# A change to a kernel

A Trainium2 kernel in raw Bass. Each change is traced through the code before it is run; then its result is given, and at the end why.

## The inputs

From the reference program:

~~~python
kernel_name = 'mk_gnn_preln_d2_gnn_r8_e1ab3c'
~~~

The reference program's inputs, by name, type and shape:

~~~text
x: float32 [12500, 32]
src: int32 [200000]
dst: int32 [200000]
edge_attr_16: float32 [200000, 16]
L0_gnn_Wf1: float32 [80, 64]
L0_gnn_bf1: float32 [64]
L0_gnn_Wf2: float32 [64, 64]
L0_gnn_bf2: float32 [64]
L0_gnn_Wn1: float32 [64, 64]
L0_gnn_bn1: float32 [64]
L0_gnn_Wn2: float32 [64, 32]
L0_gnn_bn2: float32 [32]
~~~

## The kernel

This version passes the check below. Parts that the changes do not touch are left out, as marked.

~~~python
from contextlib import ExitStack
import concourse.bass as bass
from concourse import mybir
P = 128
F32 = mybir.dt.float32
BF16 = mybir.dt.bfloat16
I32 = mybir.dt.int32
U32 = mybir.dt.uint32
ALU = mybir.AluOpType
ACT = mybir.ActivationFunctionType
AX = mybir.AxisListType.X
N, D, E, EA, HID = 12500, 32, 200000, 16, 64
NB = -(-N // P)
U = 4
R = 4
NBP = -(-(NB + 1) // (2 * U)) * 2 * U
NG = NBP // U
W = U * R
NI = -(-(-(-E // P) + NB) // W)
J = NI * W
EP = (-(-E // P) + W) * P
NP, NC = 125, E // 125
REC = HID + 3
ACC = HID + 1
FAR = 32768
BIG = float(1 << 22)
JC = J // 4
DA, DB, HC = 13, 8, 800
EA_PARTS = 8
H3 = 3 * D
SW = 4
TW = -(-(-(-E // P)) // W)
RING = 16
RG = 8 * W
NTW = TW
assert NI % 8 == 0 and NTW % 8 == 2 and RG >= NB - 1 + 3 * U
assert E % 125 == 0 and JC <= 512 and J % 4 == 0 and NI % SW == 0 and TW < NI - SW and EP >= TW * W * P and EP // P - W < TW * W
class Chain:
    def __init__(self, eng, sem, tick=None):
        self.eng, self.sem, self.n, self.base, self.tick = eng, sem, 0, 0, tick
    def link(self, ins):
        self.n += 1
        ins.then_inc(self.sem, 1)
        return self.n
    def wait(self, mark=None):
        self.eng.wait_ge(self.sem, self.base + (self.n if mark is None else mark))
        if self.tick is not None:
            self.eng.sem_inc(self.tick, 1)
    def step(self, ins):
        self.link(ins)
        self.wait()
def bcast(ap, n):
    return ap.unsqueeze(2).broadcast_to([ap.shape[0], ap.shape[1], n])
def bcast_mid(ap, n):
    return ap.unsqueeze(1).broadcast_to([ap.shape[0], n, ap.shape[1]])
def build(nc, x, sd, ea, w12_in, w3_in, wf2e_in, wn1_in, bn1_in, wn2_in, bn2_in, out):
    with ExitStack() as ctx:
        def sb(name, shape, dt=F32):
            return ctx.enter_context(nc.sbuf_tensor(name, shape, dt))
        def sem(name):
            return ctx.enter_context(nc.semaphore(name))
        def sems(name, n):
            return [sem(f"{name}{i}") for i in range(n)]
        def dram(name, shape, dt=F32):
            return nc.dram_tensor(name, shape, dt).ap()
        by_d_sd = dram("by_d_sd", [EP, 2], I32)
        by_d_ea = dram("by_d_ea", [EA, EP])
# ... lines 68 to 70 left out
        records = dram("records", [EP, REC])
# ... lines 72 to 77 left out
        before = sb("before", [P, P])
# ... lines 79 to 86 left out
        pick_i = sb("pick_i", [DA * 8, DA, DB], I32)
        pick = sb("pick", [DA * 8, DA, DB])
        hprod = sb("hprod", [DA * 8, DB, 8])
        hsum = sb("hsum", [DA * 8, DB])
        hexp = sb("hexp", [DA * 8, DA, DB])
        ncol = sb("ncol", [NB, 1])
        tail_sd = sb("tail_sd", [P, 2], I32)
        tail_rec = sb("tail_rec", [P, REC])
        w12 = sb("w12", [P, U, P])
        w3 = sb("w3", [H3 + 1 + EA, P])
        wf2e = sb("wf2e", [ACC, HID])
        wf2T = sb("wf2T", [HID, ACC])
        wflow = sb("wflow", [ACC, 2, 2 * HID])
# ... lines 100 to 108 left out
        LN_ = NBP * D
# ... lines 110 to 125 left out
        nat = raw[:, :, :].rearrange("p k j -> p (k j)")[0:NP, 0:2 * NC].rearrange("p (c k) -> p c k", k=2)
# ... lines 127 to 130 left out
        A_, B_ = DA * HC // 2, DB * HC // 2
# ... lines 132 to 153 left out
        row_next = sb("row_next", [NP, 2], I32)
# ... lines 155 to 210 left out
        fb_posi = fb_work[:, P + 3 * EA + 2:P + 3 * EA + 3].bitcast(I32)
        fb_pos, fb_dst = fb_work[:, P + 3 * EA + 3:P + 3 * EA + 4], fb_work[:, P + 3 * EA + 4:P + 3 * EA + 5]
        fb_own, fb_own2, fb_own3, fb_own4 = sem("fb_own"), sem("fb_own2"), sem("fb_own3"), sem("fb_own4")
        fb_io, fb_row_in = sem("fb_io"), sem("fb_row_in")
        pb = [ctx.enter_context(nc.psum_tensor(f"bank{i}", [P, 512], F32)) for i in range(8)]
        x_in, w_in, nat_in = sem("x_in"), sem("w_in"), sem("nat_in")
        by_d_copied, ea_copied = sem("by_d_copied"), sem("ea_copied")
        tails_set = sem("tails_set")
        consts = sem("consts")
        pool_own, dve_own, act_own = sem("pool_own"), sem("dve_own"), sem("act_own")
        rearranged = sem("rearranged")
        var_ready, std_ready, h_ready = sem("var_ready"), sem("std_ready"), sem("h_ready")
        hs_ready, hsT_ready, hT_ready, tab_ready = sem("hs_ready"), sem("hsT_ready"), sem("hT_ready"), sem("tab_ready")
        t2s_ready, t2_written = sem("t2s_ready"), sems("t2_written", 2)
        r1_ready, r2_ready, hi_ready, mid_ready, lo_ready = sem("r1_ready"), sem("r2_ready"), sem("hi_ready"), sem("mid_ready"), sem("lo_ready")
        ones_set = sem("ones_set")
        ld_nat, gs_ready = sems("ld_nat", 8), sem("gs_ready")
        hd_ps, cmb_ready, ohd32_ready = sem("hd_ps"), sem("cmb_ready"), sem("ohd32_ready")
        b1_ready = sem("b1_ready")
        hot_ready, hist_ps, hexp_ready, ncol_ps, ncol_ready = sem("hot_ready"), sem("hist_ps"), sem("hexp_ready"), sem("ncol_ps"), sem("ncol_ready")
        first_in, lt_ready, row_ps, row_ready, rows_in = sem("first_in"), sem("lt_ready"), sem("row_ps"), sem("row_ready"), sem("rows_in")
        start_ready = sem("start_ready")
# ... lines 233 to 258 left out
        N_FULL = N // P
        N_TAIL = N - N_FULL * P
        def four(eng, row, j0, top):
            return nc.values_load_multi_w_load_instructions(
                row[0:1, bass.ds(j0, U)], engines=[eng.engine], min_val=0, max_val=top,
                skip_runtime_bounds_check_because="the schedule clamps it to this range")[1]
        def window_of(eng, row, j0, top):
            return nc.values_load_multi_w_load_instructions(
                row[0:1, bass.ds(j0, W)], engines=[eng.engine], min_val=0, max_val=top,
                skip_runtime_bounds_check_because="the schedule clamps it to this range")[1]
        def rounds(eng, body):
            body(0, True, False)
            with eng.Fori(1, NI - 1) as i:
                body(i, False, False)
            body(NI - 1, False, True)
        def rounds_of(eng, n, body):
            body(0, True, False)
            with eng.Fori(1, n - 1) as i:
                body(i, False, False)
            body(n - 1, False, True)
        def span(eng, a, b, body):
            if b - a == 1:
                body(a, False, False)
            else:
                with eng.Fori(a, b) as i:
                    body(i, False, False)
        def ea_part(c):
            n = E // EA_PARTS
            return tuple(t[:, c * n:(c + 1) * n].rearrange("f (a e) -> f a e", e=125) for t in (by_d_ea, ea))
        @block.sync
        def _(sp):
            sp.dma_start(xs[:, 0:NB, :], x.rearrange("p (b f) -> p b f", f=D)).then_inc(x_in, 16)
            sp.dma_start(nat[:, :, :], sd.rearrange("(p c) k -> p c k", p=NP)).then_inc(nat_in, 16)
            sp.dma_start(row_next[0:NP - 1, :], sd.rearrange("(p c) k -> p c k", p=NP)[1:NP, 0, :]).then_inc(nat_in, 16)
            for to, of in ((w12[:, :, :].rearrange("p u c -> p (u c)"), w12_in), (w3[:, :], w3_in), (wf2e[:, :], wf2e_in), (wn1[:, :], wn1_in),
                           (bn1c[:, :], bn1_in), (wn2[:, :, :].rearrange("p k f -> p (k f)"), wn2_in), (bn2r[:, :], bn2_in)):
                sp.dma_start(to, of).then_inc(w_in, 16)
            sp.wait_ge(tails_set, 1)
            sp.dma_start(by_d_sd[0:E, :].rearrange("(p c) f -> p (c f)", p=1600),
                         sd.rearrange("(p c) f -> p (c f)", p=1600)).then_inc(by_d_copied, 16)
            for to, of in ((by_d_sd, tail_sd[:, :]), (records, tail_rec[:, :])):
                sp.dma_start(to[E:EP - W * P, :], of[0:EP - W * P - E, :]).then_inc(by_d_copied, 16)
                sp.dma_start(to[EP - W * P:EP, :].rearrange("(t p) f -> p t f", p=P), bcast_mid(of, W)).then_inc(by_d_copied, 16)
            to, of = ea_part(0)
            sp.dma_start(to, of).then_inc(ea_copied, 16)
            sp.dma_start(by_d_ea[:, E:EP].rearrange("f (t c) -> f t c", c=HID),
                         bcast_mid(tail_rec[0:EA, 0:HID], (EP - E) // HID)).then_inc(ea_copied, 16)
            def store_t2(i, first, last):
                for k in range(2):
                    sp.wait_ge(t2s_ready, i * 2 + k + 1)
                    sp.dma_start(t2_rows[bass.ds((i * 2 + k) * (U * P), U * P), :].rearrange("(u p) f -> p u f", p=P),
                                 t2s[:, k, :, :]).then_inc(t2_written[k], 16)
            rounds_of(sp, NG // 2, store_t2)
            sp.wait_ge(sched_done, 1)
            sp.wait_ge(rearranged, 1)
            sp.wait_ge(by_d_copied, 16 * 5)
            sp.wait_ge(ea_copied, 16 * 2)
            def load_sources(i, m):
                sp.dma_start(sidx[:, m, :, :], by_d_sd[bass.ds(i * (W * P), W * P), :].rearrange("(t p) k -> p t k", p=P)).then_inc(ld_nat[m], 16)
            def load_edges(i, m, first, sources):
                if sources:
                    load_sources(i + 1, (m + 1) % 8)
                for r in range(R):
                    at = four(sp, e0[1], i * W + r * U, EP - W * P)
                    if not first:
                        sp.wait_ge(relu_ready, i * R + r + 1 - R)
                    for u in range(U):
                        sp.dma_start(rec_i[:, r, u, :], by_d_sd[bass.ds(at[u], P), :]).then_inc(ld_sd[r], 16)
                    for u in range(U):
                        sp.dma_start(cmb[H3 + 1:H3 + 1 + EA, r, u, :], by_d_ea[:, bass.ds(at[u], P)]).then_inc(ld_ea[r], 16)
            load_sources(0, 0)
            for k in range(2):
                sp.wait_ge(t2_written[k], 16 * (NG // 2))
            for m in range(8):
                load_edges(m, m, m == 0, True)
            sp.wait_ge(ea_copied, 16 * (EA_PARTS + 1))
            with sp.Fori(1, NTW // 8) as s:
                for m in range(8):
                    load_edges(s * 8 + m, m, False, True)
            for m in range(8):
                load_edges(NTW // 8 * 8 + m, m, False, m < NTW % 8 - 1)
            sp.wait_ge(sched_done, 2)
            for r in range(R):
                sp.wait_ge(sct[r], 16 * U * NI)
            def load_records(i, first, last):
                for w in range(SW):
                    at = nc.values_load_multi_w_load_instructions(
                        window[0:1, bass.ds(i * SW + w, 1)], engines=[sp.engine], min_val=0, max_val=EP - W * P,
                        skip_runtime_bounds_check_because="the schedule clamps it to this range")[1][0]
                    if not first:
                        sp.wait_ge(ssum_ready, (i * SW + w + 1) * R - SW * R)
                    sp.dma_start(srec[w], records[bass.ds(at, W * P), :].rearrange("(t p) c -> p t c", p=P)).then_inc(ld_srec[w], 16)
            rounds_of(sp, NI // SW, load_records)
            sp.wait_ge(h2_ready, 1)
            sp.dma_start(h2_rows.rearrange("(b p) f -> p b f", p=P), h[:, :, :]).then_inc(h2_written, 16)
            def load_dst(i, first, windows=SW):
                for w in range(windows):
                    if not first:
                        sp.wait_ge(gh[w], 16 * W * i)
                    sp.dma_start(didx[:, w, :, :], records[bass.ds((i * SW + w) * (W * P), W * P), HID + 1:REC].bitcast(I32)
                                 .rearrange("(t p) c -> p t c", p=P)).then_inc(ld_didx[w], 16)
# ... lines 360 to 366 left out
            sp.wait_ge(y_out, 32)
            sp.wait_ge(h2_written, 16)
            for k in range(2):
                sp.wait_ge(t2_written[k], 16 * (NG // 2))
        FB_STEPS = 15
        def rearrange_edges(pool):
            sd_cols = sd.rearrange("(p c) k -> p c k", p=NP)
            ea_cols = ea.rearrange("f (p c) -> p f c", p=NP)
            last_at = pool.to_reg(EA * EP - 1)
            last_row = pool.to_reg(E - 1)
            ea_flat = by_d_ea.rearrange("f (e o) -> (f e) o", o=1)
            own = Chain(pool, fb_own)
            own.link(nc.gpsimd.memset(fb_cum, 0.0))
            own.link(nc.gpsimd.memset(fb_pT[:, 0:1], 0.0))
# ... lines 381 to 385 left out
            def count_below(c):
                cc = Chain(pool, fb_own2, pool_tick)
                cc.base = c * 3
                pool.dma_start(fb_sd, sd_cols[:, bass.ds(c, 1), :].rearrange("p a k -> p (a k)")).then_inc(fb_row_in, 16)
                pool.wait_ge(fb_row_in, 16 * (c + 1))
                pool.sem_inc(pool_tick, 1)
                cc.step(nc.gpsimd.tensor_copy(fb_dst, fb_sd[:, 1:2]))
                cc.step(nc.gpsimd.tensor_scalar(fb_lt[:, :], thr_row[0:NP, :], fb_dst[:, 0:1], None, ALU.is_gt))
                cc.step(nc.gpsimd.tensor_tensor(fb_cum, fb_cum, fb_lt[:, :], ALU.add))
# ... lines 395 to 401 left out
            def prefix_rows(p):
                c = Chain(pool, fb_own3, pool_tick)
                c.base = p
                c.step(nc.gpsimd.tensor_tensor(fb_pT[:, bass.ds(p + 1, 1)], fb_pT[:, bass.ds(p, 1)], fb_cT[:, bass.ds(p, 1)], ALU.add))
# ... lines 406 to 409 left out
            def prefix_blocks(b):
                c = Chain(pool, fb_own4, pool_tick)
                c.base = b
                c.step(nc.gpsimd.tensor_tensor(fb_brow[:, bass.ds(b + 1, 1)], fb_brow[:, bass.ds(b, 1)], fb_trow[:, bass.ds(b, 1)], ALU.add))
# ... lines 414 to 423 left out
            def column(c):
                own = Chain(pool, fb_own, pool_tick)
                own.base = c * FB_STEPS + fixed
                pool.dma_start(fb_sd[:, :], sd_cols[:, bass.ds(c, 1), :].rearrange("p a k -> p (a k)")).then_inc(fb_ld, 16)
                pool.dma_start(fb_ea[:, :], ea_cols[:, :, bass.ds(c, 1)].rearrange("p f a -> p (f a)")).then_inc(fb_ld, 16)
                pool.wait_ge(fb_ld, 32 * (c + 1))
                pool.sem_inc(pool_tick, 1)
# ... lines 431 to 443 left out
                nc.gpsimd.indirect_dma_start(
                    out=by_d_sd, out_offset=bass.IndirectOffsetOnAxis(ap=fb_posi[:, :].bitcast(U32), axis=0),
                    in_=fb_sd[:, :], in_offset=None, bounds_check=last_row, oob_is_err=False).then_inc(fb_sc[EA // 2], 16)
                for f in range(EA):
                    nc.gpsimd.indirect_dma_start(
                        out=ea_flat, out_offset=bass.IndirectOffsetOnAxis(ap=fb_epos[:, f:f + 1].bitcast(U32), axis=0),
                        in_=fb_ea[:, f:f + 1], in_offset=None, bounds_check=last_at, oob_is_err=False).then_inc(fb_sc[f // 2], 16)
                for f in range(EA // 2):
                    pool.wait_ge(fb_sc[f], 32 * (c + 1))
                    pool.sem_inc(pool_tick, 1)
                pool.wait_ge(fb_sc[EA // 2], 16 * (c + 1))
                pool.sem_inc(pool_tick, 1)
            with pool.Fori(0, NC) as c:
                column(c)
        @block.gpsimd
        def _(pool):
            nc.gpsimd.memset(xs[:, NB:NBP, :], 0.0)
            nc.gpsimd.memset(tail_rec[:, 0:HID + 1], 0.0)
            nc.gpsimd.memset(wflow[:, :, :], 0.0)
            nc.gpsimd.memset(tail_sd[:, 0:1], 0)
            nc.gpsimd.memset(tail_sd[:, 1:2], FAR)
            nc.gpsimd.memset(tail_rec[:, HID + 1:HID + 2].bitcast(I32), FAR)
            nc.gpsimd.memset(tail_rec[:, HID + 2:HID + 3].bitcast(I32), 0).then_inc(tails_set, 1)
            own = Chain(pool, pool_own)
            nc.gpsimd.iota(iota128[:, :], [[1, P]], base=0, channel_multiplier=0, allow_small_or_imprecise_dtypes=True)
            nc.gpsimd.iota(iota_h[:, :], [[1, P]], base=0, channel_multiplier=0, allow_small_or_imprecise_dtypes=True)
            nc.gpsimd.iota(iota_blk1[:, :], [[1, NB]], base=1, channel_multiplier=0, allow_small_or_imprecise_dtypes=True)
# ... lines 471 to 479 left out
            for m, op in ((before, ALU.is_gt), (upto, ALU.is_ge), (ident, ALU.is_equal), (ident_h, ALU.is_equal), (before_h, ALU.is_gt)):
                ins = nc.gpsimd.affine_select(out=m[:, :], in_=ones[:, :], compare_op=op, fill=0.0, base=0,
                                              pattern=[[1, P]], channel_multiplier=-1)
            ins.then_inc(consts, 1)
            pool.wait_ge(viol_ready, 1)
            pool.dma_start(viol_row[:, :], viol[:, 2:3]).then_inc(viol_in, 16)
            pool.wait_ge(by_d_copied, 16 * 5)
            pool.wait_ge(flag_ready, 1)
            unsorted_edges = pool.value_load(flag[0:1, 0:1], min_val=0, max_val=1 << 20)
            with pool.If(unsorted_edges > 0):
                pool.wait_ge(ea_copied, 16 * 2)
                with nc.allow_non_contiguous_dma(reason="small"):
                    rearrange_edges(pool)
            with pool.Else():
                pool.sem_inc(pool_tick, 1)
            nc.gpsimd.memset(rec[:, :, :, HID:HID + 1], 1.0).then_inc(rearranged, 1)
            with nc.allow_non_contiguous_dma(reason="one index of each row"):
                pool.dma_start(first_i[:, :], by_d_sd[0:E, :].rearrange("(p c) k -> p c k", p=NP)[:, 0, 1:2]).then_inc(first_in, 16)
            pool.wait_ge(row_ready, 1)
            nc.gpsimd.indirect_dma_start(
                out=rows, out_offset=None, in_=by_d_sd[0:E, :].rearrange("(p c) k -> p (c k)", p=NP),
                in_offset=bass.IndirectOffsetOnAxis(ap=row_i[:, :].bitcast(U32), axis=0)).then_inc(rows_in, 16)
            for k in range(2):
                pool.wait_ge(t2_written[k], 16 * (NG // 2))
# ... lines 504 to 508 left out
            def gather_t2(s, m, r):
                if r == 0:
                    pool.wait_ge(ld_nat[m], 16 * (s + 1))
                    pool.sem_inc(pool_tick, 1)
                for u in range(U):
                    nc.gpsimd.indirect_dma_start(
                        out=ring[:, m * W + r * U + u, :], out_offset=None, in_=t2_rows,
                        in_offset=bass.IndirectOffsetOnAxis(ap=sidx[:, m, r * U + u, 0:1].bitcast(U32), axis=0)).then_inc(gat[r], 16)
            def scatter_records(i, r):
                pool.wait_ge(pos_ready, i * R + r + 1)
                pool.sem_inc(pool_tick, 1)
                pool.wait_ge(relu_ready, i * R + r + 1)
                pool.sem_inc(pool_tick, 1)
                for u in range(U):
                    nc.gpsimd.indirect_dma_start(
                        out=records, out_offset=bass.IndirectOffsetOnAxis(ap=pos[:, r, u:u + 1].bitcast(U32), axis=0),
                        in_=rec[:, r, u, :], in_offset=None, bounds_check=end, oob_is_err=False).then_inc(sct[r], 16)
            def edges(s, gathers):
                for m in range(8):
                    for r in range(R):
                        m2, r2 = m + (r + 2) // R, (r + 2) % R
                        if m2 < gathers:
                            gather_t2(s + m2 // 8, m2 % 8, r2)
                        scatter_records(s * 8 + m, r)
# ... lines 533 to 539 left out
            pool.wait_ge(sum_ready, NI * R)
            def src_one_hots(i, first, last):
                for w in range(SW):
                    pool.wait_ge(src_rows_ready, i * SW + w + 1)
# ... lines 544 to 558 left out
            def gather_h2(i, first, windows=RING):
                for w in range(windows):
                    k = w % SW
                    pool.wait_ge(ld_didx[k], 16 * (i * (RING // SW) + w // SW + 1))
                    pool.sem_inc(pool_tick, 1)
                    if not first:
                        pool.wait_ge(nsum_ready, R * (i * RING + w - RING + behind))
                        pool.sem_inc(pool_tick, 1)
                    for t in range(W):
                        nc.gpsimd.indirect_dma_start(
                            out=h2g[:, w * W + t, :], out_offset=None, in_=h2_rows,
                            in_offset=bass.IndirectOffsetOnAxis(ap=didx[:, k, t, 1:2].bitcast(U32), axis=0)).then_inc(gh[k], 16)
            gather_h2(0, True)
            with pool.Fori(1, TW // RING) as i:
                gather_h2(i, False)
            gather_h2(TW // RING, False, TW % RING)
        @block.scalar
        def _(act):
            act.wait_ge(wf2T_ps, 1)
            nc.scalar.activation(wf2T[:, :], pb[6][0:HID, 0:ACC], ACT.Copy).then_inc(wf2T_ready, 1)
            act.wait_ge(wflow_ps, 1)
            for k in range(2):
                ins = nc.scalar.activation(wflow[:, k, k * HID:(k + 1) * HID], pb[6][0:ACC, 0:HID], ACT.Copy)
            ins.then_inc(wflow_ready, 1)
            act.wait_ge(var_ready, 1)
            nc.scalar.activation(stat[:, 1, :], stat[:, 1, :], ACT.Sqrt).then_inc(std_ready, 1)
            for c in range(1, EA_PARTS):
                to, of = ea_part(c)
                act.dma_start(to, of).then_inc(ea_copied, 16)
            act.wait_ge(h_ready, 1)
            def stage_h(i, k, first):
                if not first:
                    act.wait_ge(hsT_ready, i * 2 + k - 1)
                    act.sem_inc(act_tick, 1)
                nc.scalar.activation(hs[:, k, :].rearrange("p (u f) -> p u f", u=U), h[:, bass.ds((i * 2 + k) * U, U), :], ACT.Copy).then_inc(hs_ready, 1)
            def tables(i, first, last):
                for k in range(2):
                    act.wait_ge(hsT_ready, i * 2 + k + 1)
# ... lines 597 to 618 left out
            def transposed(i, r):
                v = i * R + r + 1
                act.wait_ge(tp_ready, v)
                nc.scalar.activation(oht_h[:, r % 2, :, :].rearrange("p u n -> p (u n)"), oht_ps, ACT.Copy).then_inc(oht_ready, 1)
            def expanded(i, r):
                v = i * R + r + 1
                act.wait_ge(hd_ps, v)
                act.sem_inc(act_tick, 1)
                nc.scalar.activation(cmb[0:H3, r, :, :].rearrange("p u n -> p (u n)"), pb[1][0:H3, :], ACT.Copy).then_inc(cmb_ready, 1)
                act.wait_ge(ohd_ready, v)
                act.sem_inc(act_tick, 1)
                nc.scalar.activation(ohd[:, r % 2, :, :], ohd_h[:, r % 2, :, :], ACT.Copy).then_inc(ohd32_ready, 1)
            def hidden(i, r, first):
                v = i * R + r + 1
                act.wait_ge(pre_ready, v)
                pre = pb[2][:, :].rearrange("p (u c) -> p u c", u=U)
                if not (first and r == 0):
                    act.wait_ge(sum_ready, v - 1)
                nc.scalar.activation(rf[:, :, 0:HID], pre[:, :, 0:HID], ACT.Relu)
                if not first:
                    act.wait_ge(sct[r], 16 * U * i)
                    act.sem_inc(act_tick, 1)
                nc.scalar.copy(rec[:, r, :, HID + 1:REC].bitcast(I32), rec_i[:, r, :, :])
                nc.scalar.activation(rec[:, r, :, 0:HID], pre[:, :, HID:P], ACT.Relu).then_inc(relu_ready, 1)
            def edges(i, first, last):
                for r in range(R):
                    hidden(i, r, first)
                    if r < R - 1:
                        expanded(i, r + 1)
                    elif not last:
                        expanded(i + 1, 0)
                    if r < R - 2:
                        transposed(i, r + 2)
                    elif not last:
                        transposed(i + 1, r + 2 - R)
            transposed(0, 0)
            expanded(0, 0)
            transposed(0, 1)
            rounds(act, edges)
            def record_indices(i, first, last):
                for w in range(SW):
                    act.wait_ge(ld_srec[w], 16 * (i + 1))
                    act.sem_inc(act_tick, 1)
                    for r in range(R):
                        j0 = (i * SW + w) * W + r * U
                        at = four(act, e0[0], j0, W - 1)
                        for u in range(U):
                            ins = nc.scalar.copy(pairs[:, bass.ds(j0 + u, 1), :].rearrange("p a k -> p (a k)"),
                                                 srec[w][:, bass.ds(at[u], 1), HID + 1:REC].bitcast(I32).rearrange("p a k -> p (a k)"))
                        ins.then_inc(pair_ready, 1)
            rounds_of(act, NI // SW, record_indices)
            def nodes(i, first, last):
                for k in range(2):
                    act.wait_ge(accT_ps, i * 2 + k + 1)
                    nc.scalar.activation(accT[:, k, :], pb[k][0:ACC, :], ACT.Copy).then_inc(accT_ready, 1)
                act.wait_ge(node_ps, i + 1)
                nc.scalar.activation(nodeT, pb[2][:, :], ACT.Relu, bias=bn1c[:, :]).then_inc(node_ready, 1)
# ... lines 676 to 679 left out
        def _(pe):
            def histogram(m):
                pe.wait_ge(hot_ready, m + 1)
                for g in range(HC // 8):
                    ins = nc.tensor.matmul(pb[7][0:DA * 8, 0:DB * 8], hot_a[m][:, g, :, :].rearrange("p a k -> p (a k)"), hot_b[m][:, :, g * 8:(g + 1) * 8],
                                           start=m == 0 and g == 0, stop=m == 1 and g == HC // 8 - 1)
                ins.then_inc(hist_ps, 1)
            pe.wait_ge(consts, 1)
            pe.wait_ge(w_in, 16 * N_W)
            nc.tensor.transpose(pb[6][0:HID, 0:ACC], wf2e[:, :], ident[0:ACC, 0:ACC]).then_inc(wf2T_ps, 1)
            pe.wait_ge(wf2T_ready, 1)
            nc.tensor.matmul(pb[6][0:ACC, 0:HID], wf2T[:, :], wn1[:, :], start=True, stop=True).then_inc(wflow_ps, 1)
            pe.wait_ge(wflow_ready, 1)
            def transpose_h(i, k):
                pe.wait_ge(hs_ready, i * 2 + k + 1)
                nc.tensor.transpose(pb[k][:, 0:P], hs[:, k, :], ident[:, :]).then_inc(hsT_ready, 1)
            def tables(i, first, last):
                for k in range(2):
                    if not first:
                        pe.wait_ge(t2s_ready, i * 2 + k - 1)
                        pe.sem_inc(pe_tick, 1)
                    pe.wait_ge(hT_ready, i * 2 + k + 1)
                    for u in range(U):
                        ins = nc.tensor.matmul(pb[2 + k][:, u * P:(u + 1) * P], hT[:, k, :], w12[:, u, :], start=True, stop=True)
                    ins.then_inc(tab_ready, 1)
                if not last:
                    for k in range(2):
                        transpose_h(i + 1, k)
            def tile_counts(k):
                n = 1 - k
                pe.wait_ge(tiles_ready, n + 1)
                nc.tensor.matmul(pb[7][0:NB, 482:483], upto[0:NB, 0:NB], tile_col[:, 3:4], start=True, stop=True).then_inc(tend_ready, 1)
            def schedule(k, c):
                n = 1 - k
                w = n * (J // JC) + c
                if c == 0:
                    pe.wait_ge(ge_ready, n + 1)
                if w > 0:
                    pe.wait_ge(sched_read, w)
                cols = ge[:, c * JC:(c + 1) * JC]
                nc.tensor.matmul(pb[6][:, 0:JC], c128[:, :], cols, start=True, stop=True)
                nc.tensor.matmul(pb[7][0:1, HCOL:HCOL + JC], slack_h[:, k:k + 1], cols, start=True, stop=True).then_inc(sched_ps, 1)
# ... lines 722 to 754 left out
            def transposes(i, r):
                v = i * R + r + 1
                pe.wait_ge(ohd_ready, v)
                pe.sem_inc(pe_tick, 1)
                for u in range(U):
                    ins = nc.tensor.transpose(oht_ps[:, u * P:(u + 1) * P], ohd_h[:, r % 2, u, :], ident_h[:, :])
                ins.then_inc(tp_ready, 1)
            def expand(i, r, very_first=False):
                v = i * R + r + 1
                at = four(pe, blk[1], i * W + r * U, NB)
                if not very_first:
                    pe.wait_ge(cmb_ready, v - 1)
                    pe.sem_inc(pe_tick, 1)
                pe.wait_ge(oht_ready, v)
                pe.sem_inc(pe_tick, 1)
                for u in range(U):
                    ins = nc.tensor.matmul(pb[1][0:H3, u * P:(u + 1) * P], h3[:, bass.ds(at[u], 1), :].rearrange("p a c -> p (a c)"), oht_h[:, r % 2, u, :],
                                           start=True, stop=True)
                ins.then_inc(hd_ps, 1)
            def hidden(i, r, gathered):
                v = i * R + r + 1
                at = four(pe, gs_row, i * W + r * U, RG - 1)
                if gathered:
                    pe.wait_ge(gat[r], 16 * U * (i + 1))
                    pe.sem_inc(pe_tick, 1)
                pe.wait_ge(ld_ea[r], 16 * U * (i + 1))
                pe.sem_inc(pe_tick, 1)
                pe.wait_ge(cmb_ready, v)
                pe.sem_inc(pe_tick, 1)
                for u in range(U):
                    p = pb[2][:, u * P:(u + 1) * P]
                    nc.tensor.matmul(p, ident[:, :], ring[:, bass.ds(at[u], 1), :].rearrange("p a c -> p (a c)"), start=True, stop=False)
                    ins = nc.tensor.matmul(p, cmb[:, r, u, :], w3[:, :], start=False, stop=True)
                ins.then_inc(pre_ready, 1)
            def counts(i, r, first):
                v = i * R + r + 1
                o = ohs[:, r % 2, :, :]
                if not (first and r == 0):
                    pe.wait_ge(q_read, v - 1)
                    pe.sem_inc(pe_tick, 1)
                pe.wait_ge(ohs_ready, v)
                nc.tensor.matmul(q[:, 0:U, :], before_h[:, :], o, start=True, stop=False)
                nc.tensor.matmul(q[:, U, :], ones_h[:, :], o[:, 0, :], start=False, stop=False)
                nc.tensor.matmul(q[:, 1:U, :], ones_h[:, :], bcast_mid(o[:, 0, :], U - 1), start=False, stop=False)
                for c in range(1, U):
                    ins = nc.tensor.matmul(q[:, c + 1:U + 1, :], ones_h[:, :], bcast_mid(o[:, c, :], U - c), start=False, stop=c == U - 1)
                ins.then_inc(q_ready, 1)
            def sums(i, r, first):
                v = i * R + r + 1
                if not (first and r == 0):
                    pe.wait_ge(acc_done, v - 1)
                    pe.sem_inc(pe_tick, 1)
                pe.wait_ge(relu_ready, v)
                pe.sem_inc(pe_tick, 1)
                pe.wait_ge(ohd32_ready, v)
                for u in range(U):
                    ins = nc.tensor.matmul(pb[3][:, u * ACC:(u + 1) * ACC], ohd[:, r % 2, u, :], rf[:, u, :], start=True, stop=True)
                ins.then_inc(sum_ready, 1)
            def edges(i, first, last, gathered=True):
                for r in range(R):
                    hidden(i, r, gathered)
                    if r < R - 1:
                        expand(i, r + 1)
                    elif not last:
                        expand(i + 1, 0)
                    counts(i, r, first)
                    sums(i, r, first)
                    if r < R - 2:
                        transposes(i, r + 2)
                    elif not last:
                        transposes(i + 1, r + 2 - R)
            pe.wait_ge(ones_set, 1)
            transposes(0, 0)
            expand(0, 0, True)
            transposes(0, 1)
            edges(0, True, False)
            with pe.Fori(1, NTW) as i:
                edges(i, False, False)
            with pe.Fori(NTW, NI - 1) as i:
                edges(i, False, False, False)
            edges(NI - 1, False, True, False)
            def sum_records(i, first, last):
                for w in range(SW):
                    at = window_of(pe, e0[0], (i * SW + w) * W, W - 1)
# ... lines 839 to 852 left out
            def transpose_sums(i, k, first):
                if not first:
                    pe.wait_ge(accT_ready, i * 2 + k - 1)
                    pe.sem_inc(pe_tick, 1)
                pe.wait_ge(accs_ready, i * 2 + k + 1)
                for u in range(U):
                    ins = nc.tensor.transpose(pb[k][0:ACC, u * P:(u + 1) * P], accs[:, k, u, :], ident[:, :])
                ins.then_inc(accT_ps, 1)
            def nodes(i, first, last):
                if not first:
                    pe.wait_ge(node_ready, i)
# ... lines 864 to 904 left out
        def _(dve):
            own = Chain(dve, dve_own)
            def centre(links, src, cols, lnt):
                mean = stat[:, 0, cols]
                links.step(nc.vector.reduce_sum(mean, src[:, cols, :], axis=AX))
                links.step(nc.vector.tensor_scalar(mean, mean, 1.0 / D, None, ALU.mult))
                links.step(nc.vector.tensor_tensor(h[:, cols, :], src[:, cols, :], bcast(mean, D), ALU.subtract))
                links.step(nc.vector.tensor_tensor(lnt[:, cols, :], h[:, cols, :], h[:, cols, :], ALU.mult))
                links.step(nc.vector.reduce_sum(stat[:, 1, cols], lnt[:, cols, :], axis=AX))
            def scale_relu(var_sem, std_sem):
                nc.vector.tensor_scalar(stat[:, 1, :], stat[:, 1, :], 1.0 / D, 1e-5, ALU.mult, ALU.add).then_inc(var_sem, 1)
                dve.wait_ge(std_sem, 1)
                own.step(nc.vector.reciprocal(stat[:, 0, :], stat[:, 1, :]))
                own.step(nc.vector.tensor_tensor(h[:, :, :], h[:, :, :], bcast(stat[:, 0, :], D), ALU.mult))
                return nc.vector.tensor_scalar(h[:, :, :], h[:, :, :], 0.0, None, ALU.max)
# ... lines 920 to 924 left out
            nc.vector.tensor_scalar(pick[:, :, :], pick_i[:, :, :], 0.0, None, ALU.is_equal)
            dve.wait_ge(x_in, 16)
            dve.wait_ge(tails_set, 1)
            centre(own, xs, slice(0, NBP), ln_tmp)
            scale_relu(var_ready, std_ready).then_inc(h_ready, 1)
            dve.wait_ge(nat_in, 32)
            own.step(nc.vector.tensor_scalar(blk_i, nat[:, :, 1], 7, None, ALU.arith_shift_right))
            own.step(nc.vector.tensor_copy(nblk, blk_i))
# ... lines 933 to 944 left out
            def digit_one_hots(m):
                cols = slice(m * HC, (m + 1) * HC)
                for a in range(DA):
                    nc.vector.tensor_scalar(hot_a[m][:, :, a, :], digits[:, 0, cols].rearrange("p (g k) -> p g k", k=8), float(a), None, ALU.is_equal)
                for b in range(DB):
                    ins = nc.vector.tensor_scalar(hot_b[m][:, b, :], digits[:, 1, cols], float(b), None, ALU.is_equal)
                ins.then_inc(hot_ready, 1)
# ... lines 952 to 973 left out
            for n, k in enumerate((1, 0)):
# ... lines 975 to 978 left out
                else:
                    dve.wait_ge(hist_ps, 2)
                    own.step(nc.vector.tensor_tensor(hprod[:, :, :], hist, same[:, :, :], ALU.mult))
                    own.step(nc.vector.reduce_sum(hsum[:, :], hprod[:, :, :], axis=AX))
                    nc.vector.tensor_tensor(hexp[:, :, :], pick[:, :, :], bcast_mid(hsum[:, :], DA), ALU.mult).then_inc(hexp_ready, 1)
                    dve.wait_ge(ncol_ps, 1)
                    nc.vector.tensor_copy(ncol[:, :], pb[7][0:NB, 483:484]).then_inc(ncol_ready, 1)
# ... lines 986 to 1029 left out
            def small_of(r):
                return [small[:, r % 2, m, :] for m in range(7)]
            def dst_row(i, r):
                dloc = small_of(r)[0]
                dve.wait_ge(ld_sd[r], 16 * U * (i + 1))
                floats = chain.link(nc.vector.tensor_copy(sdf[:, r % 2, :, :], rec_i[:, r, :, :]))
                blocks = chain.link(nc.vector.tensor_scalar(sblk[:, r % 2, :], rec_i[:, r, :, 0], 7, None, ALU.arith_shift_right))
                chain.wait(floats)
                row = chain.link(nc.vector.tensor_tensor(dloc, sdf[:, r % 2, :, 1], base_row[1][:, bass.ds(i * W + r * U, U)], ALU.subtract))
                return row
            def dst_one_hot(r, row):
                dloc, clamp, valid, key, off, skey, _ = small_of(r)
                chain.wait(row)
                for u in range(U):
                    ins = nc.vector.tensor_scalar(ohd_h[:, r % 2, u, :], iota_h[:, :], dloc[:, u:u + 1], None, ALU.is_equal)
                ins.then_inc(ohd_ready, 1)
                clamped = chain.link(nc.vector.tensor_scalar(clamp, dloc, 0.0, float(P - 1), ALU.max, ALU.min))
                chain.link(nc.vector.tensor_scalar(skey, sblk[:, r % 2, :], 1.0, None, ALU.add))
                return clamped
            def src_one_hot(r, clamped):
                dloc, clamp, valid, key, off, skey, _ = small_of(r)
                chain.wait(clamped)
                chain.step(nc.vector.tensor_tensor(valid, clamp, dloc, ALU.is_equal))
                keyed = chain.link(nc.vector.tensor_tensor(key, skey, valid, ALU.mult))
                chain.link(nc.vector.tensor_scalar(off, valid, -BIG, BIG, ALU.mult, ALU.add))
                chain.wait(keyed)
                nc.vector.tensor_tensor(ohs[:, r % 2, :, :], bcast_mid(iota_blk1[:, :], U), bcast(key, NB), ALU.is_equal).then_inc(ohs_ready, 1)
            def add_step(dst, at, src, width, u):
                to = dst[:, bass.ds(at[u], 1), :].rearrange("p a c -> p (a c)")
                return nc.vector.tensor_tensor(to, to, src[:, u * width:(u + 1) * width], ALU.add)
# ... lines 1060 to 1092 left out
            per = R * (8 + 3 + 3)
            def edges(i, first, last):
                chain.n, chain.base = FRONT, i * per
                for r in range(R):
                    positions(i, r, first)
                    ahead = (i, r + 2) if r < R - 2 else None if last else (i + 1, r + 2 - R)
                    add_and_prepare(i, r, first, ahead)
                assert last or chain.n == FRONT + per, (chain.n, FRONT, per)
            for r in range(2):
                src_one_hot(r, dst_one_hot(r, dst_row(0, r)))
            FRONT = chain.n
# ... lines 1104 to 1107 left out
            AHEAD = R - 1
            def src_rows(i, w):
                cols = bass.ds((i * SW + w) * W, W)
                dve.wait_ge(pair_ready, (i * SW + w + 1) * R)
                dve.sem_inc(dve_tick, 1)
                return schain.link(nc.vector.tensor_tensor(pairs[:, cols, 0], pairs[:, cols, 0], base_row[0][:, cols], ALU.subtract))
            def src_row_one_hot(i, w, r, u):
                col = bass.ds((i * SW + w) * W + r * U + u, 1)
                ins = nc.vector.tensor_scalar(s_oh[r][:, u, :], iota128[:, :], pairs[:, col, 0], None, ALU.is_equal)
                if u == DVE_HOT[-1]:
                    ins.then_inc(soh_ready, 1)
            def records_summed(i, first, last):
                schain.n = 0
                added = None
# ... lines 1122 to 1156 left out
            def stage_sums(i, k, first):
                if not first:
                    dve.wait_ge(accT_ps, i * 2 + k - 1)
                    dve.sem_inc(dve_tick, 1)
                nc.vector.tensor_copy(accs[:, k, :, :], acc[:, bass.ds((i * 2 + k) * U, U), :]).then_inc(accs_ready, 1)
# ... lines 1162 to 1167 left out
            def centre_x1(i):
                nchain.n, nchain.base = 0, i * 5
                dve.wait_ge(x1_done, (i + 1) * 2)
                dve.sem_inc(dve_tick, 1)
                centre(nchain, xs, bass.ds(i * 2 * U, 2 * U), lnt)
                assert nchain.n == 5
            def nodes(i, first, last):
                if not last:
                    for k in range(2):
                        stage_sums(i + 1, k, False)
                if not first:
                    centre_x1(i - 1)
                dve.wait_ge(outp_ps, i + 1)
                dve.sem_inc(dve_tick, 1)
                for k in range(2):
                    to = xs[:, bass.ds((i * 2 + k) * U, U), :]
                    nc.vector.tensor_tensor(to, to, pb[5][:, 0:U * 2 * D].rearrange("p (u k f) -> p u k f", u=U, k=2)[:, :, k, :], ALU.add).then_inc(x1_done, 1)
            rounds_of(dve, NG // 2, nodes)
            centre_x1(NG // 2 - 1)
# ... lines 1187 to 1189 left out
            def neighbour_one_hot(i, w, r, u):
                col = bass.ds((i * SW + w) * W + r * U + u, 1)
                ins = nc.vector.tensor_tensor(s_oh[r][:, u, :], iota128[:, :], pairs[:, col, 0].broadcast_to([P, P]), ALU.is_equal)
                if u == U - 1:
                    ins.then_inc(noh_ready, 1)
            def neighbours(i, first, last):
                gchain.n = 0
                added = None
# ... lines 1198 to 1217 left out
N_W = 7
HCOL = 64
DVE_HOT, POOL_HOT = (0, 2), (1, 3)
def kernel(**inputs):
# ... lines 1222 to 1226 left out
    first, second, edge = w["Wf1"][0:D], w["Wf1"][D:2 * D], w["Wf1"][2 * D:2 * D + EA]
# ... lines 1228 to 1231 left out
        w12[u * D:(u + 1) * D, u, :] = np.concatenate([second, first], axis=1)
    as_dst = np.concatenate([first, second], axis=1)
    twice = np.concatenate([w["bf1"], w["bf1"]])[None, :]
    wn2 = np.zeros((2 * HID, 2, D), np.float32)
    for k in range(2):
        wn2[k * HID:(k + 1) * HID, k, :] = w["Wn2"]
    laid = {"x": x.reshape(NB, P, D).transpose(1, 0, 2).reshape(P, NB * D),
            "sd": np.stack([inputs["src"], inputs["dst"]], axis=1), "ea": inputs["edge_attr_16"].T,
            "w12": w12.reshape(P, U * P), "w3": np.concatenate([as_dst, as_dst, as_dst, twice, np.concatenate([edge, edge], axis=1)], axis=0),
            "wf2e": np.concatenate([w["Wf2"], w["bf2"][None, :]], axis=0), "wn1": w["Wn1"],
            "bn1": np.concatenate([w["bn1"], w["bn1"]])[:, None], "wn2": wn2.reshape(2 * HID, 2 * D), "bn2": w["bn2"][None, :]}
    arrays, args = {}, []
    for name, a in laid.items():
        a = np.ascontiguousarray(a)
        arrays[f"in_{name}"] = a
        args.append(nc.dram_tensor(f"in_{name}", a.shape, mybir.dt.from_np(a.dtype), kind="ExternalInput").ap())
    args.append(nc.dram_tensor("out_x", (N, D), F32, kind="ExternalOutput").ap())
# ... lines 1249 to 1252 left out
~~~

## The check

Each version is built for the chip and then run in the instruction-level simulator with its race detector on. The run must end, and the outputs must be finite and agree with the reference within bounds. A version can fail by a data race, a semaphore race, a deadlock, NaN or inf, wrong values, a read of memory that it has not written, or a refusal by the build. The simulator fills memory that was never written with NaN and refuses most reads of bytes that still belong to an earlier tile.

## Change 1, to the kernel above

~~~diff
--- before.py
+++ after.py
@@ -90,7 +90,6 @@
         hsum = sb("hsum", [DA * 8, DB])
         hexp = sb("hexp", [DA * 8, DA, DB])
         ncol = sb("ncol", [NB, 1])
-        tail_sd = sb("tail_sd", [P, 2], I32)
         tail_rec = sb("tail_rec", [P, REC])
         w12 = sb("w12", [P, U, P])
         w3 = sb("w3", [H3 + 1 + EA, P])
@@ -214,7 +213,7 @@
         fb_io, fb_row_in = sem("fb_io"), sem("fb_row_in")
         pb = [ctx.enter_context(nc.psum_tensor(f"bank{i}", [P, 512], F32)) for i in range(8)]
         x_in, w_in, nat_in = sem("x_in"), sem("w_in"), sem("nat_in")
-        by_d_copied, ea_copied = sem("by_d_copied"), sem("ea_copied")
+        by_d_copied, ea_copied, tail_written = sem("by_d_copied"), sem("ea_copied"), sem("tail_written")
         tails_set = sem("tails_set")
         consts = sem("consts")
         pool_own, dve_own, act_own = sem("pool_own"), sem("dve_own"), sem("act_own")
@@ -283,26 +282,17 @@
                 with eng.Fori(a, b) as i:
                     body(i, False, False)
         def ea_part(c):
-            n = E // EA_PARTS
-            return tuple(t[:, c * n:(c + 1) * n].rearrange("f (a e) -> f a e", e=125) for t in (by_d_ea, ea))
+            n = EP // EA_PARTS
+            return tuple(t[:, c * n:(c + 1) * n].rearrange("f (a e) -> f a e", e=n // 16) for t in (by_d_ea, ea))
         @block.sync
         def _(sp):
             sp.dma_start(xs[:, 0:NB, :], x.rearrange("p (b f) -> p b f", f=D)).then_inc(x_in, 16)
-            sp.dma_start(nat[:, :, :], sd.rearrange("(p c) k -> p c k", p=NP)).then_inc(nat_in, 16)
-            sp.dma_start(row_next[0:NP - 1, :], sd.rearrange("(p c) k -> p c k", p=NP)[1:NP, 0, :]).then_inc(nat_in, 16)
+            sp.dma_start(nat[:, :, :], sd[0:E, :].rearrange("(p c) k -> p c k", p=NP)).then_inc(nat_in, 16)
+            sp.dma_start(row_next[0:NP - 1, :], sd[0:E, :].rearrange("(p c) k -> p c k", p=NP)[1:NP, 0, :]).then_inc(nat_in, 16)
             for to, of in ((w12[:, :, :].rearrange("p u c -> p (u c)"), w12_in), (w3[:, :], w3_in), (wf2e[:, :], wf2e_in), (wn1[:, :], wn1_in),
                            (bn1c[:, :], bn1_in), (wn2[:, :, :].rearrange("p k f -> p (k f)"), wn2_in), (bn2r[:, :], bn2_in)):
                 sp.dma_start(to, of).then_inc(w_in, 16)
-            sp.wait_ge(tails_set, 1)
-            sp.dma_start(by_d_sd[0:E, :].rearrange("(p c) f -> p (c f)", p=1600),
-                         sd.rearrange("(p c) f -> p (c f)", p=1600)).then_inc(by_d_copied, 16)
-            for to, of in ((by_d_sd, tail_sd[:, :]), (records, tail_rec[:, :])):
-                sp.dma_start(to[E:EP - W * P, :], of[0:EP - W * P - E, :]).then_inc(by_d_copied, 16)
-                sp.dma_start(to[EP - W * P:EP, :].rearrange("(t p) f -> p t f", p=P), bcast_mid(of, W)).then_inc(by_d_copied, 16)
-            to, of = ea_part(0)
-            sp.dma_start(to, of).then_inc(ea_copied, 16)
-            sp.dma_start(by_d_ea[:, E:EP].rearrange("f (t c) -> f t c", c=HID),
-                         bcast_mid(tail_rec[0:EA, 0:HID], (EP - E) // HID)).then_inc(ea_copied, 16)
+            sp.dma_start(by_d_sd.rearrange("(p c) f -> p (c f)", p=EP // P), sd.rearrange("(p c) f -> p (c f)", p=EP // P)).then_inc(by_d_copied, 16)
             def store_t2(i, first, last):
                 for k in range(2):
                     sp.wait_ge(t2s_ready, i * 2 + k + 1)
@@ -311,8 +301,8 @@
             rounds_of(sp, NG // 2, store_t2)
             sp.wait_ge(sched_done, 1)
             sp.wait_ge(rearranged, 1)
-            sp.wait_ge(by_d_copied, 16 * 5)
-            sp.wait_ge(ea_copied, 16 * 2)
+            sp.wait_ge(by_d_copied, 16)
+            sp.wait_ge(ea_copied, 16)
             def load_sources(i, m):
                 sp.dma_start(sidx[:, m, :, :], by_d_sd[bass.ds(i * (W * P), W * P), :].rearrange("(t p) k -> p t k", p=P)).then_inc(ld_nat[m], 16)
             def load_edges(i, m, first, sources):
@@ -331,7 +321,9 @@
                 sp.wait_ge(t2_written[k], 16 * (NG // 2))
             for m in range(8):
                 load_edges(m, m, m == 0, True)
-            sp.wait_ge(ea_copied, 16 * (EA_PARTS + 1))
+            sp.wait_ge(ea_copied, 16 * EA_PARTS)
+            sp.dma_start(records[E:EP - W * P, :], tail_rec[0:EP - W * P - E, :]).then_inc(tail_written, 16)
+            sp.dma_start(records[EP - W * P:EP, :].rearrange("(t p) f -> p t f", p=P), bcast_mid(tail_rec[:, :], W)).then_inc(tail_written, 16)
             with sp.Fori(1, NTW // 8) as s:
                 for m in range(8):
                     load_edges(s * 8 + m, m, False, True)
@@ -340,6 +332,7 @@
             sp.wait_ge(sched_done, 2)
             for r in range(R):
                 sp.wait_ge(sct[r], 16 * U * NI)
+            sp.wait_ge(tail_written, 32)
             def load_records(i, first, last):
                 for w in range(SW):
                     at = nc.values_load_multi_w_load_instructions(
@@ -370,8 +363,8 @@
                 sp.wait_ge(t2_written[k], 16 * (NG // 2))
         FB_STEPS = 15
         def rearrange_edges(pool):
-            sd_cols = sd.rearrange("(p c) k -> p c k", p=NP)
-            ea_cols = ea.rearrange("f (p c) -> p f c", p=NP)
+            sd_cols = sd[0:E, :].rearrange("(p c) k -> p c k", p=NP)
+            ea_cols = ea[:, 0:E].rearrange("f (p c) -> p f c", p=NP)
             last_at = pool.to_reg(EA * EP - 1)
             last_row = pool.to_reg(E - 1)
             ea_flat = by_d_ea.rearrange("f (e o) -> (f e) o", o=1)
@@ -460,8 +453,6 @@
             nc.gpsimd.memset(xs[:, NB:NBP, :], 0.0)
             nc.gpsimd.memset(tail_rec[:, 0:HID + 1], 0.0)
             nc.gpsimd.memset(wflow[:, :, :], 0.0)
-            nc.gpsimd.memset(tail_sd[:, 0:1], 0)
-            nc.gpsimd.memset(tail_sd[:, 1:2], FAR)
             nc.gpsimd.memset(tail_rec[:, HID + 1:HID + 2].bitcast(I32), FAR)
             nc.gpsimd.memset(tail_rec[:, HID + 2:HID + 3].bitcast(I32), 0).then_inc(tails_set, 1)
             own = Chain(pool, pool_own)
@@ -483,11 +474,11 @@
             ins.then_inc(consts, 1)
             pool.wait_ge(viol_ready, 1)
             pool.dma_start(viol_row[:, :], viol[:, 2:3]).then_inc(viol_in, 16)
-            pool.wait_ge(by_d_copied, 16 * 5)
+            pool.wait_ge(by_d_copied, 16)
             pool.wait_ge(flag_ready, 1)
             unsorted_edges = pool.value_load(flag[0:1, 0:1], min_val=0, max_val=1 << 20)
             with pool.If(unsorted_edges > 0):
-                pool.wait_ge(ea_copied, 16 * 2)
+                pool.wait_ge(ea_copied, 16 * EA_PARTS)
                 with nc.allow_non_contiguous_dma(reason="small"):
                     rearrange_edges(pool)
             with pool.Else():
@@ -574,6 +565,10 @@
             gather_h2(TW // RING, False, TW % RING)
         @block.scalar
         def _(act):
+            act.wait_ge(x_in, 16)
+            for c in range(EA_PARTS):
+                to, of = ea_part(c)
+                act.dma_start(to, of).then_inc(ea_copied, 16)
             act.wait_ge(wf2T_ps, 1)
             nc.scalar.activation(wf2T[:, :], pb[6][0:HID, 0:ACC], ACT.Copy).then_inc(wf2T_ready, 1)
             act.wait_ge(wflow_ps, 1)
@@ -582,9 +577,6 @@
             ins.then_inc(wflow_ready, 1)
             act.wait_ge(var_ready, 1)
             nc.scalar.activation(stat[:, 1, :], stat[:, 1, :], ACT.Sqrt).then_inc(std_ready, 1)
-            for c in range(1, EA_PARTS):
-                to, of = ea_part(c)
-                act.dma_start(to, of).then_inc(ea_copied, 16)
             act.wait_ge(h_ready, 1)
             def stage_h(i, k, first):
                 if not first:
@@ -644,16 +636,13 @@
                 for r in range(R):
                     hidden(i, r, first)
                     if r < R - 1:
+                        transposed(i, r + 1)
                         expanded(i, r + 1)
                     elif not last:
+                        transposed(i + 1, 0)
                         expanded(i + 1, 0)
-                    if r < R - 2:
-                        transposed(i, r + 2)
-                    elif not last:
-                        transposed(i + 1, r + 2 - R)
             transposed(0, 0)
             expanded(0, 0)
-            transposed(0, 1)
             rounds(act, edges)
             def record_indices(i, first, last):
                 for w in range(SW):
@@ -814,19 +803,18 @@
                 for r in range(R):
                     hidden(i, r, gathered)
                     if r < R - 1:
+                        transposes(i, r + 1)
+                    elif not last:
+                        transposes(i + 1, 0)
+                    counts(i, r, first)
+                    if r < R - 1:
                         expand(i, r + 1)
                     elif not last:
                         expand(i + 1, 0)
-                    counts(i, r, first)
                     sums(i, r, first)
-                    if r < R - 2:
-                        transposes(i, r + 2)
-                    elif not last:
-                        transposes(i + 1, r + 2 - R)
             pe.wait_ge(ones_set, 1)
             transposes(0, 0)
             expand(0, 0, True)
-            transposes(0, 1)
             edges(0, True, False)
             with pe.Fori(1, NTW) as i:
                 edges(i, False, False)
@@ -1235,8 +1223,12 @@
     wn2 = np.zeros((2 * HID, 2, D), np.float32)
     for k in range(2):
         wn2[k * HID:(k + 1) * HID, k, :] = w["Wn2"]
+    sd = np.zeros((EP, 2), inputs["src"].dtype)
+    sd[0:E, 0], sd[0:E, 1], sd[E:EP, 1] = inputs["src"], inputs["dst"], FAR
+    ea = np.zeros((EA, EP), np.float32)
+    ea[:, 0:E] = np.asarray(inputs["edge_attr_16"]).T
     laid = {"x": x.reshape(NB, P, D).transpose(1, 0, 2).reshape(P, NB * D),
-            "sd": np.stack([inputs["src"], inputs["dst"]], axis=1), "ea": inputs["edge_attr_16"].T,
+            "sd": sd, "ea": ea,
             "w12": w12.reshape(P, U * P), "w3": np.concatenate([as_dst, as_dst, as_dst, twice, np.concatenate([edge, edge], axis=1)], axis=0),
             "wf2e": np.concatenate([w["Wf2"], w["bf2"][None, :]], axis=0), "wn1": w["Wn1"],
             "bn1": np.concatenate([w["bn1"], w["bn1"]])[:, None], "wn2": wn2.reshape(2 * HID, 2 * D), "bn2": w["bn2"][None, :]}
~~~

### Trace

1. Hunks in order.
 - `tail_sd` goes away, and semaphore `tail_written` is added.
 - `ea_part` splits EP columns instead of E.
 - SP: `nat` and `row_next` read `sd[0:E, :]`. One DMA fills all of `by_d_sd`. The `tails_set` wait, the tail DMAs and ea part 0 leave SP.
 - SP waits become `by_d_copied` 16 and `ea_copied` 16, then `16 * EA_PARTS`. Two `records` tail DMAs follow the first eight `load_edges`, and a `tail_written` 32 wait precedes `load_records`.
 - The fallback slices `sd` and `ea` to E. Pool loses the `tail_sd` memsets, and its waits become 16 and 128.
 - ACT issues all eight ea parts early, after `x_in`.
 - ACT and PE edge loops: transposes run one round ahead instead of two, and `counts` moves before `expand`.
 - Host: `sd` and `ea` are padded to EP.

2. Shapes. ceil(200000/128) = 1563, so NI = ceil(1661/16) = 104 and EP = 1579·128 = 202112. `n = EP // EA_PARTS` = 25264, and `n // 16` = 1579, so `f (a e)` gives a = 16 exactly. Eight parts cover 202112 columns. The `by_d_sd` copy splits as 1579 × 128 rows. That is at most 1579 runs, far below 65,535 descriptors. The shapes agree.

3. Padding values. Host `sd` has zeros with `sd[E:EP, 1] = FAR`, the pair that the removed `tail_sd` held. Host `ea` columns E..EP are zero, as were the values of `tail_rec[0:EA, 0:HID]`. The dtype of `sd` is that of `src`. `FAR` and `EP` are module globals. Rows E..EP of `by_d_sd` and `by_d_ea` are therefore written before the loads, by the whole copies.

4. Semaphore totals. `by_d_copied` now gets one DMA, 16, and both printed waits ask for 16. `ea_copied` gets 8·16 = 128, and the full waits ask for `16 * EA_PARTS` = 128. `tail_written` gets 32 and is awaited at 32. No printed wait keeps an old total.

5. Can `sp.wait_ge(ea_copied, 16)` pass before part 0 has landed? All eight DMAs are issued by ACT onto one semaphore, and the Trainium skill's DMA page warns that in-flight DMAs sharing a semaphore can fill one another's count. On hardware terms the wait alone does not prove part 0. The earlier code asked for a partial count too: `16 * 2` on a semaphore that SP and ACT both increment. That does not make the new wait exact. What reduces the exposure is position: it follows every `store_t2` round, `sched_done` and `rearranged`, while the parts are issued after `x_in`. Those lines do not formally order part 0, so this stays a small residual for B or C.

6. Does part 0 cover the loads behind that wait? Eight windows of 16 tiles of 128 edges are at most 16384 edges, below 25264. Windows 8 onward follow `sp.wait_ge(ea_copied, 16 * EA_PARTS)`. The unsorted path waits for 128 before it scatters into `by_d_ea`, and SP then waits on `rearranged`. Coverage holds.

7. Is `tail_rec` set when SP reads it without `tails_set`? DVE has `dve.wait_ge(tails_set, 1)` ahead of `h_ready`. ACT waits `h_ready` before `stage_h` and the tables, and SP waits `t2s_ready`. SP also waits `rearranged`, a later Pool instruction. The order reaches the memsets through DVE.

8. Do the tail DMAs collide with record scatters? SP writes rows 200000..200063 (64 rows) and 200064..202111 (16·128 rows). Pool's scatters from window 6 on may be in flight beside them, with nothing ordering the two. `off` is `valid * -BIG + BIG`, so invalid edges get BIG added and fall out of bounds. Valid edges number E, and the sorted positions belong below E. The definition of `end` and the final position sum are left out. On the printed lines the rows touched are disjoint. A detector that took the whole of `records` as an indirect write's footprint would see a conflict. The successive unordered scatters of one round also share that footprint, though on one queue. The reader side closes at `sp.wait_ge(tail_written, 32)`.

9. PE and ACT order, first trips. PE: transposes(0), expand(0), then hidden(0), transposes(1), counts(0), expand(1), sums(0). ACT: transposed(0), expanded(0), then hidden(0), transposed(1), expanded(1). `expand(1)` waits `oht_ready` 2, from transposed(1), which needs `tp_ready` 2. PE issues that before counts. `counts(0)` needs `ohs_ready` 1, from the DVE prologue. `sums(0)` needs `relu_ready` 1 and `ohd32_ready` 1, both earlier on ACT. No cycle appears.

10. Middle trip, round v. transposes(v+1) needs `ohd_ready` v+1, prepared by DVE in round v−1, whose inputs are q and sums of v−1, issued earlier by PE. ACT hidden(v) waits `sum_ready` v−1, and those sums follow expand(v), whose `oht_ready` comes from ACT's round v−1. At r = 3 both engines use `(i + 1, 0)`, and on the last window both skip it. The counts match at 416 rounds.

11. Overwrites. `oht_ps` is rewritten by transposes(v+1) after expand(v) waited `oht_ready` v, so ACT's read is finished. `oht_h[(v+1)%2]` is rewritten after `tp_ready` v+1. PE issued expand(v−1) before those transposes, and matmuls complete in program order. `ohd[(v+1)%2]` was read by sums(v−1), and ACT hidden(v) waits `sum_ready` v−1. `pb[1]` is guarded by `cmb_ready` v−1, and `pb[2]` by sums' `relu_ready` wait. The bank of `oht_ps` is left out.

12. `ohd_h[v%2]`, rewritten by DVE for v+2: its readers are transposes(v) and ACT's `ohd` copy. Formerly `q_ready` v followed expand(v+1), whose `oht_ready` came after that copy. Now counts(v) precedes expand(v+1), so `q_ready` alone no longer implies it. `sum_ready` v still does, through `pe.wait_ge(ohd32_ready, v)`. The wait ahead of `dst_one_hot` in `add_and_prepare` is left out. Its additions read `pb[3]` and need `sum_ready`, but whether that wait comes first is not printed.

13. Weighing. No certain fault is found. Residual risks are the unordered `records` writes by SP and Pool, the weakened `q_ready` implication, and the shared `ea_copied` count, all pointing to B or C. The riskiest new access is the tail write into `records`, closed by disjoint rows and by `sp.wait_ge(tail_written, 32)` before the reads. A pass is expected.

Verdict before the run: it passes the check (chance of passing: 73 in 100).

### Result

The version failed with a semaphore race.

~~~text
SemaphoreRace: SP (I-104) waits for semaphore $110 ea_copied >= 16, which can be met by Activation (I-8966) (incremented it to 16) and also by Activation (I-8973) (incremented it to 128): on hardware the wait may pass after either.
~~~

## Trying a fix

Step 5 found this. The message's 16 and 128 belong to Activation's first and eighth `ea_part` DMAs; SP's `sp.wait_ge(ea_copied, 16)` names neither. Only the full total, `16 * EA_PARTS`, proves part 0; raising the wait needs no extra semaphore. Other printed `ea_copied` waits already ask it.

~~~diff
--- before.py
+++ after.py
@@ -303,5 +303,5 @@
             sp.wait_ge(rearranged, 1)
             sp.wait_ge(by_d_copied, 16)
-            sp.wait_ge(ea_copied, 16)
+            sp.wait_ge(ea_copied, 16 * EA_PARTS)
             def load_sources(i, m):
                 sp.dma_start(sidx[:, m, :, :], by_d_sd[bass.ds(i * (W * P), W * P), :].rearrange("(t p) k -> p t k", p=P)).then_inc(ld_nat[m], 16)
~~~

Eight DMAs of 16 give exactly 128, so no smaller set of increments can meet the wait. Activation issues all eight after `x_in` alone, so SP cannot block them. The later identical wait becomes redundant and harmless. What may still surface are the `records` tail writes beside Pool's scatters, from step 8, and the reuse of `ohd_h` from step 12. Neither is certain from the printed lines, so a pass is more likely than not. Chance of passing: 71 in 100.

The patched version passed the check.

The run confirms the repair in the simulator; it was not run on a chip. Asking for the full 128 cures the ambiguous wait, but adds more order than needed: by step 6 the first eight windows lie within part 0, provided that the schedule, whose lines are left out, fills its tiles in edge order. The overlap of their loads with parts 1 to 7 is given up. SP's later `sp.wait_ge(ea_copied, 16 * EA_PARTS)` is now redundant and could go.

## Why change 1 failed

A wait at a partial count names no one DMA when the DMAs' increments are unordered. An increment that the wait does not count is safe if it is ordered after the wait or after the increments that the wait counts. The ACT loop has no wait between its eight issues, so parts 1 to 7 are ordered after neither.

A chip can be harmed too: the Trainium skill's DMA page reports stale data read on trn2 after such a wait. Here the wait stands late in SP's stream, so an actual stale load would need a very late part 0 (not run).

Before the change, `16 * 2` was a partial count as well. No printed line closes it, and its pass settles nothing about the chip.

The trace in hindsight. Step 5 went wrong in its weighing. It had the warning and the missing order in hand, then let "position" shrink the finding to "a small residual for B or C". Position is no ordering: no printed line behind `store_t2`, `sched_done` or `rearranged` waits on `ea_copied` on the sorted path, where Pool skips its 128 wait. The step also cited the earlier kernel's partial count, which, as it said itself, does not make the new wait exact.

The totals of step 4 are right, and step 5 took up the one `ea_copied` wait below its total. That comparison, on printed lines, points to the semaphore race before any run.

Step 13 is false in "No certain fault is found" and in expecting a pass: the ambiguous wait does not depend on timing, and it should have come first instead of last among three. The shape counts (EP = 202112, parts of 25264, 416 rounds) recount correctly. The other two residuals, the `records` writes and the `q_ready` implication, stand unchanged in the patched version, which passed, so the checker did not object to them.

To carry over. When a change puts several DMAs in flight on one semaphore, compare every wait with that semaphore's full outstanding total; a wait below it is safe if each increment that it leaves out is ordered after the wait or after the increments that it counts, and a late place in the stream is not an order.
